# A change to a kernel

A Trainium2 kernel in raw Bass. Each change is traced through the code before it is run; then its result is given, and at the end why.

## The inputs

From the reference program:

~~~python
kernel_name = 'mk_perceiver_d2_seqx_r2_e4c3b0'
~~~

The reference program's inputs, by name, type and shape:

~~~text
x: float32 [1, 512, 512]
ctx_1024: float32 [1, 8192, 512]
mask_BxS2_bk0: bool [1, 8192]
mask_Bx1xSxS2_ik1: int32 [1, 1, 512, 8192]
L0_xattn_Wq: float32 [512, 512]
L0_xattn_bq: float32 [512]
L0_xattn_Wkv: float32 [1024, 512]
L0_xattn_bkv: float32 [1024]
L0_xattn_qn_w: float32 [32]
L0_xattn_qn_b: float32 [32]
L0_xattn_kn_w: float32 [32]
L0_xattn_kn_b: float32 [32]
L0_xattn_Wo: float32 [512, 512]
L0_xattn_bo: float32 [512]
L0_attn_w_qkv: float32 [512, 1536]
L0_attn_b_qkv: float32 [1536]
L0_attn_w_out: float32 [512, 512]
L0_attn_b_out: float32 [512]
L0_ffn_router: float32 [512, 8]
L0_ffn_W1: float32 [8, 512, 2048]
L0_ffn_W2: float32 [8, 2048, 512]
L1_xattn_Wq: float32 [512, 512]
L1_xattn_bq: float32 [512]
L1_xattn_Wk: float32 [512, 512]
L1_xattn_bk: float32 [512]
L1_xattn_Wv: float32 [512, 512]
L1_xattn_bv: float32 [512]
L1_xattn_Wo: float32 [512, 512]
L1_xattn_bo: float32 [512]
L1_attn_cantor_coords: float32 [1024]
L1_attn_Wq: float32 [512, 512]
L1_attn_Wk: float32 [512, 512]
L1_attn_Wv: float32 [512, 512]
L1_attn_Wo: float32 [512, 512]
L1_attn_bo: float32 [512]
L1_ffn_Wg: float32 [512, 8]
L1_ffn_W1: float32 [8, 512, 1024]
L1_ffn_W2: float32 [8, 1024, 512]
~~~

## The kernel

This version passes the check below. Parts that the changes do not touch are left out, as marked.

~~~python
from contextlib import ExitStack
import numpy as np
import concourse.bass as bass
from concourse import mybir
F32 = mybir.dt.float32
BF16 = mybir.dt.bfloat16
I32 = mybir.dt.int32
U8 = mybir.dt.uint8
ALU = mybir.AluOpType
ACT = mybir.ActivationFunctionType
AX = mybir.AxisListType
P = 128
D = 512
T = 512
NQ = T // P
DC = D // P
# ... lines 17 to 72 left out
class Attention:
    def __init__(self, name, wq, wk, wv, wo, bo, fixed=None, count=None, norm=False, row_mask=False,
# ... lines 75 to 78 left out
        self.norm = norm
        self.row_mask = row_mask
# ... lines 81 to 84 left out
        if fixed is not None:
# ... lines 86 to 89 left out
        self.order = list(range(KT_))[::-1] if fixed == 0 else list(range(KT_))
        self.bq, self.bk, self.bv = [f"{name}_b{x}" if name != "L1a" else "zero" for x in "qkv"]
class Chip:
    pass
def blocks_to_do(eng, m, L):
    if L.fixed is not None:
        return 1
    return eng.value_load(m.CTL[0:1, L.count:L.count + 1], min_val=0, max_val=NB)
UNWAITED = []
def wait_alone(eng, sem, value):
    eng.wait_ge(sem, value)
    eng.sem_inc(UNWAITED[0], 1)
def to_raise(m, loops, further={}):
# ... lines 103 to 105 left out
    m.raises += [(sem, 1 + further.get(sem, 0)) for sem in fresh]
    return 1
def raise_all(nc, m):
# ... lines 109 to 111 left out
    for sem, amount in raises:
        nc.gpsimd.sem_inc(sem, amount)
def one(j):
    return slice(j, j + 1) if isinstance(j, int) else bass.ds(j, 1)
def first_iterations(nc, i):
    return nc.s_assert_within(i, 0, NB // 4 - 1, skip_runtime_bounds_check_because="inside If(i < NB // 4)")
def active_loop(eng, n, body, also=None):
    with eng.Fori(0, NB // 4) as group:
        with eng.If(group * 4 < n):
            with eng.Fori(0, 4) as j:
# ... lines 122 to 124 left out
                if also is not None:
                    also(i)
def over_blocks(eng, L, n, body):
    if L.fixed is not None:
# ... lines 129 to 131 left out
def active_blocks(nc, m, tag, count):
# ... lines 133 to 136 left out
    class Parts:
# ... lines 138 to 149 left out
        def vector(dve):
# ... lines 151 to 164 left out
            v.tensor_scalar(LST, m.ramp[0:NB, 1:NB + 1], POS, F, ALU.is_equal, ALU.mult).then_inc(steps_done, 1)
# ... lines 166 to 169 left out
        def tensor(pe):
# ... lines 171 to 176 left out
            t.matmul(m.bank[3][0:1, 1:1 + NB], m.index[0:NB, 0:1], LST, start=True, stop=True).then_inc(products_done, 1)
    return Parts
def unmasked_blocks(nc, m, tag, unmasked, count):
    steps_done, products_done = m.sem(tag + "_dve"), m.sem(tag + "_pe")
    F, POS, LST, RF = m.small[0:NB, 80:81], m.small[0:NB, 82:83], m.small[0:NB, 84:84 + NB], m.small[:, 116:120]
    class Parts:
        listed, listed_at = steps_done, 12
        @staticmethod
        def vector(dve):
# ... lines 186 to 195 left out
            v.tensor_scalar(m.RN[:, :], m.RA[:, :], NEG, None, ALU.mult).then_inc(steps_done, 1)
            v.tensor_scalar(m.RNROW[:, :], m.RAROW[:, :], NEG, None, ALU.mult).then_inc(steps_done, 1)
# ... lines 198 to 202 left out
            v.tensor_scalar(LST, m.ramp[0:NB, 1:NB + 1], POS, F, ALU.is_equal, ALU.mult).then_inc(steps_done, 1)
# ... lines 204 to 207 left out
        def tensor(pe):
# ... lines 209 to 223 left out
            t.matmul(m.bank[3][0:1, 1:1 + NB], m.index[0:NB, 0:1], LST, start=True, stop=True).then_inc(products_done, 1)
    return Parts
def normalised_rows(nc, m, tag):
    steps_done, std_ready, transposed, copied = m.sem(tag + "_ln"), m.sem(tag + "_ln_sqrt"), m.sem(tag + "_ln_tr"), m.sem(tag + "_ln_xnt")
    ST, MV, SD = m.small[:, 0:24], m.small[:, 24:32], m.small[:, 32:36]
    class Parts:
        ready = copied
        @staticmethod
        def vector(dve):
# ... lines 233 to 243 left out
            for t in range(NQ):
                v.tensor_scalar(m.XN[:, t, :], m.X[:, t, :], MV[:, 2 * t:2 * t + 1], SD[:, t:t + 1],
                                ALU.subtract, ALU.mult).then_inc(steps_done, 1)
# ... lines 247 to 269 left out
def normalised_tiles(nc, m, n, turned):
# ... lines 271 to 273 left out
    class Parts:
        ready = copied
        @staticmethod
        def vector(dve, q):
# ... lines 278 to 286 left out
            v.tensor_scalar(m.XN[:, q, :], m.X[:, q, :], MV[:, 2 * q:2 * q + 1], SD[:, q:q + 1],
                            ALU.subtract, ALU.mult).then_inc(steps_done, 1)
# ... lines 289 to 306 left out
def centre(dve, v, W, MW, centred, x):
    Wg = W[:, :, x * P:(x + 1) * P].rearrange("p c (h f) -> p c h f", f=HD)
    mean = MW[:, DC * G * x:DC * G * (x + 1)].rearrange("p (c h) -> p c h", h=G)
    v.tensor_reduce(mean, Wg, AX.X, ALU.add).then_inc(centred, 1)
    dve.wait_ge(centred, 3 * x + 1)
    v.tensor_scalar(mean, mean, 1.0 / HD, None, ALU.mult).then_inc(centred, 1)
    dve.wait_ge(centred, 3 * x + 2)
    v.tensor_tensor(Wg, Wg, mean.unsqueeze(3).to_broadcast([P, DC, G, HD]), ALU.subtract).then_inc(centred, 1)
def rows(g, n=HD):
    return slice(HD * g, HD * g + n)
def row_maxima(nc, m, L):
    n = L.name + "_max"
    dyn, norm = L.fixed is None, L.norm
    N = normalised_rows(nc, m, n) if dyn and not L.keys_begun else None
    U = unmasked_blocks(nc, m, n + "_blocks", m.UNMASKED[:, :, :], L.lists) if L.lists is not None else None
    S = active_blocks(nc, m, n + "_active", L.count) if L.first else None
    keys_centred = m.sem(n + "_wk_centred", norm)
    whole = dyn and not L.row_mask
    counting = norm
    wq_loaded, wv_loaded = m.sem(n + "_wq", norm), m.sem(n + "_wv", not L.keys_begun)
    steps_done, centred = m.sem(n + "_dve"), m.sem(n + "_centred", norm)
    q_projected, q_read = m.sem(n + "_qproj"), m.sem(n + "_qread")
    biases_read, query_ready = (m.sem(n + x, norm) for x in ("_bmean", "_qfull"))
    q_variance, q_root, q_inverse, q_spread, q_scaled = (m.sem(n + x, norm) for x in ("_qvar", "_qroot", "_qrstd", "_qspread", "_qscaled"))
    zeroed, slots_cleared, slots_zeroed = m.sem(n + "_zeroed", dyn), m.sem(n + "_slots", L.fixed == 0), m.sem(n + "_parts_zero")
    if not dyn:
        m.bias_loaded = m.sem(n + "_parts")
    m.fresh = []
    context_loaded, values_context = m.sem(n + "_ctx", dyn), m.sem(n + "_ctxv", dyn)
    mask_loaded, k_projected, k_read = m.sem(n + "_mask"), m.sem(n + "_kproj"), m.sem(n + "_kread")
# ... lines 337 to 342 stand in the diff
    keys_stored = [m.sem(f"{n}_kstored{c}", dyn) for c in range(DC)]
    count_loaded, counted = [m.sem(f"{n}_count_mask{u}", counting) for u in range(4)], m.sem(n + "_counted", counting)
    NS = DC * NQ
    QF = m.QF
    KSRC, VSRC = (m.CT, m.CTV) if dyn else (m.XNT, m.XNT)
    NK = DC + 1 if norm else DC
    values_list = [("v", kb, d) for kb in range(KT_) for d in range(DC)]
    beside, beside_last = ([("k", c, d) for c in range(DC) for d in range(DC)] + values_list), values_list
    if not dyn:
        beside_last = [(x, c, d) for c in range(1, DC) for x in "kq" for d in range(DC)] + values_list
    def after_quad(k, todo, first=0):
        k, n = k - first, NS - first
        return todo[k * len(todo) // n:(k + 1) * len(todo) // n] if k >= 0 else []
    VAR_AFTER, INVERSE_AFTER, SPREAD_AFTER = 8, (9, 10), 11
    order = list(range(NS))
    if norm:
        order.insert(SPREAD_AFTER + 1, "spread")
    NPAIR = 2 * len(order)
    PRE = 2 if norm else 0
    begun = L.keys_begun
# ... lines 363 to 368 stand in the diff
    def first_pair(i):
        return i * NPAIR + PRE + B
    def chunk_scored(i, c):
        return first_pair(i) + 2 * (order.index(c * NQ + NQ - 1) + 1)
    def spread_pair(i):
        return first_pair(i) + 2 * order.index("spread")
    def value_bank(kb):
        return m.bank[7 - kb % 2] if dyn else m.bank[6 + kb % 2]
    def block_of(eng, j):
        at = slice(L.count + 1 + j, L.count + 2 + j) if isinstance(j, int) else bass.ds(j + (L.count + 1), 1)
        return bass.ds(eng.value_load(m.CTL[0:1, at], min_val=0, max_val=NB - 1), 1)
    class Parts:
        @staticmethod
        def sync(sp):
            if S:
                sp.wait_ge(S.listed, S.listed_at)
            nb = blocks_to_do(sp, m, L)
            def load_context(j, t, sem):
                sp.dma_start(t[:, :, :], m.d["ctx"][block_of(sp, j)].rearrange("a p c k -> (a p) c k")).then_inc(sem, 16)
            def load_mask(j):
                b = block_of(sp, j)
                if L.row_mask:
                    sp.dma_start(m.MI[:, :, :], m.d["mask_q"][b].rearrange("a p t k -> (a p) t k")).then_inc(mask_loaded, 16)
                else:
                    sp.dma_start(m.KMW[:, :], m.d["keymask"][b].to_broadcast([P, KB // 4])).then_inc(mask_loaded, 16)
            def keep_keys(j, c):
                wait_alone(sp, keys_final, j * DC + c + 1 + B)
                sp.dma_start(m.KSAVE[one(j), :, c, :].rearrange("a p n -> (a p) n"), m.KF[:, c, :]).then_inc(keys_stored[c], 16)
# ... lines 397 to 399 left out
            if dyn and not begun:
# ... lines 401 to 405 left out
            if dyn and not begun:
                load_mask(0)
            for t, src, sem in ((m.WQ, L.wq, wq_loaded), (m.WV, L.wv, wv_loaded)):
                if not begun and (dyn or t is m.WV):
                    sp.dma_start(t[:, :, :], m.d[src].rearrange("(c p) n -> p c n", p=P)).then_inc(sem, 16)
            if not dyn:
                sp.dma_start(m.MB[:, :, :], m.d["biases"][L.fixed, 0]).then_inc(mask_loaded, 16)
# ... lines 413 to 415 left out
                    sp.wait_ge(m.bias_loaded, 16 * BIAS_PARTS[L.fixed])
                    sp.dma_start(m.XS[:, :], m.d["zeros"].to_broadcast(list(m.XS.shape))).then_inc(slots_cleared, 16)
                    sp.wait_ge(slots_cleared, 16)
                return nb
            sp.wait_ge(k_projected, DC + B)
            with sp.If(nb > 1):
                load_context(1, m.CT, context_loaded)
            if begun:
                with sp.If(nb < 2):
                    load_context(0, m.CT, context_loaded)
            sp.wait_ge(q_projected, DC)
            load_context(0, m.CTV, values_context)
            for c in range(DC):
                keep_keys(0, c)
            def load_counted(i):
                with sp.If(i < NB // 4):
                    i4 = first_iterations(nc, i)
                    wait_alone(sp, counted, i * 4 * NQ + B)
                    for u in range(4):
                        sp.dma_start(m.COUNT[u], m.d["mask_q"][bass.ds(i4 * 4 + u, 1)].rearrange("a p t k -> (a p) t k")).then_inc(count_loaded[u], 16)
            def body(i):
# ... lines 437 to 443 stand in the diff
                        load_context(i + 2, m.CT, context_loaded)
                    keep_values(i, 0)
                    keep_values(i, 1)
                    for c in range(DC - 1):
                        keep_keys(i + 1, c)
                    keep_values(i, 2)
                    keep_values(i, 3)
                    with sp.If(i + 2 < nb):
                        load_context(i + 1, m.CTV, values_context)
                    keep_keys(i + 1, DC - 1)
            def count_rest(i):
                with sp.If(i >= nb):
                    load_counted(i)
            active_loop(sp, nb, body, count_rest if counting else None)
            for sem in values_stored + keys_stored:
                wait_alone(sp, sem, nb * 16 + B)
            return nb
        @staticmethod
        def tensor(pe):
            if S:
                S.tensor(pe)
            t = nc.tensor
            def project_keys(j, x, d):
                bank = m.bank[6 + x % 2] if dyn else m.bank[6]
                if x == 0 and norm and isinstance(j, int):
                    pe.wait_ge(first_context[d], 16 + B)
                if d == 0:
                    if x == 0 and dyn and not (norm and isinstance(j, int)):
                        pe.wait_ge(context_loaded, j * 16 + 16 + B)
                        if not isinstance(j, int):
                            pe.wait_ge(v_read, (j - 1) * KT_ + B)
                    if dyn:
                        pe.wait_ge(k_read, j * NK + max(0, x - 1) + B)
                    elif x:
                        pe.wait_ge(k_read, x)
                n0 = T // 2 if x == 0 and not dyn else 0
                last = t.matmul(bank[:, n0:], m.WK[:, d, x * P:(x + 1) * P], KSRC[:, d, n0:], start=d == 0, stop=d == DC - 1)
                if d == DC - 1:
                    last.then_inc(k_projected, 1)
            def project_queries(c, d):
# ... lines 484 to 488 left out
                n0 = T // 2 if c == 0 and not dyn else (NQ - 1) * P if c < 2 and begun else 0
# ... lines 490 to 492 left out
            def variances(j):
                pe.wait_ge(k_read, j * NK + DC - 1 + B)
# ... lines 495 to 498 left out
            def project_values(i, kb, d, keys_before, tokens):
                if d == 0:
                    if kb == 0:
                        if tokens is m.CTV and dyn:
                            pe.wait_ge(values_context, i * 16 + 16 + B)
                        if tokens is m.CT:
# ... lines 505 to 507 left out
                        pe.wait_ge(k_read, keys_before * NK - (NK - DC) + B)
                    elif kb == 1:
                        if dyn:
                            pe.wait_ge(k_read, keys_before * NK + B)
# ... lines 512 to 518 left out
            def spread(j, before, at):
                pe.wait_ge(inverse_ready, j * 4 + 4 + B)
                for half in range(2):
                    pe.wait_ge(scores_taken, before + max(0, 2 * at - 2 + half))
                    for e in range(2):
                        c = 2 * half + e
                        last = t.matmul(m.pair[(2 * at + half) % 3][:, e, :], m.head_rows[rows(c), :], m.RSTD[rows(c), :],
                                        start=True, stop=True)
                    last.then_inc(scores_ready, 1)
            def quad(i, at, k):
                c, q = k // NQ, k % NQ
                k0, k1 = L.keys_of[q]
                if q == 0:
                    pe.wait_ge(query_ready if norm else q_read, c + 1)
                    pe.wait_ge(keys_final if dyn else k_read, i * DC + c + 1 + B)
                for half in range(2):
                    pe.wait_ge(scores_taken, first_pair(i) + max(0, 2 * at - 2 + half))
                    for e in range(2):
                        g = 2 * half + e
                        last = t.matmul(m.pair[(2 * at + half) % 3][:, e, k0:k1], QF[rows(g), c, q * P:(q + 1) * P],
                                        m.KF[rows(g), c, k0:k1], start=True, stop=not whole)
                    if not whole:
                        last.then_inc(scores_ready, 1)
                if not whole:
                    return
                if k == 0:
                    pe.wait_ge(bias_ready, i + 1 + B)
                for half in range(2):
                    for e in range(2):
                        g = 2 * half + e
                        last = t.matmul(m.pair[(2 * at + half) % 3][:, e, :], m.PICK[rows(g, 4), :], m.KEYROW[rows(g, 4), :],
                                        start=False, stop=True)
                    last.then_inc(scores_ready, 1)
# ... lines 552 to 554 left out
            def scores(i, ahead):
                for at, k in enumerate(order if ahead else range(NS)):
                    if k == "spread":
                        spread(i + 1, first_pair(i), at)
# ... lines 559 to 608 left out
            if not begun:
# ... lines 610 to 618 left out
            if norm:
                pe.wait_ge(inverse_ready, 4 + B)
                for half in range(2):
                    for e in range(2):
                        c = 2 * half + e
                        last = t.matmul(m.pair[1 + half][:, e, :], m.head_rows[rows(c), :], m.RSTD[rows(c), :], start=True, stop=True)
                    last.then_inc(scores_ready, 1)
                pe.wait_ge(k_read, NK + B)
# ... lines 627 to 630 left out
            else:
                pe.wait_ge(centred, 3 * DC)
                project_queries(3, 0)
                pe.wait_ge(scores_taken, PRE + B)
# ... lines 635 to 639 left out
            if not begun:
# ... lines 641 to 645 left out
            def body(i):
                with pe.If(i + 1 < nb):
                    scores(i, True)
                with pe.If(i + 1 >= nb):
                    if begun:
# ... lines 651 to 656 left out
        def scalar(act, at_last):
# ... lines 658 to 666 left out
            def keys(j, c):
                if dyn:
                    act.wait_ge(keys_final, j * DC + B)
                act.wait_ge(k_projected, j * NK + c + 1 + B)
# ... lines 671 to 674 left out
                a.activation((m.KW if dyn else m.KF)[:, c, :], bank, ACT.Identity, bias=b).then_inc(k_read, 1)
            def key_roots(j):
                act.wait_ge(k_projected, j * NK + DC + 1 + B)
                a.activation(m.RSTD, m.bank[6], ACT.Sqrt, bias=m.EPS[:, :]).then_inc(k_read, 1)
            def finish_keys(j, c, free):
                act.wait_ge(scores_taken, (B if free is None else spread_pair(free)) + c // 2 + 1)
                act.wait_ge(keys_stored[c], j * 16 + B)
                if free is not None:
                    act.wait_ge(scores_ready, chunk_scored(free, c))
                a.activation(m.KF[:, c, :], m.KW[:, c, :], ACT.Identity, bias=m.vec("kn_b")[:, 0:1],
                             scale=m.vec("kn_w")[:, 0:1]).then_inc(keys_final, 1)
# ... lines 686 to 713 left out
                return nb
            if not begun:
                act.wait_ge(steps_done, 6)
                keys(0, 0)
                N.root(act)
                for c in range(1, DC - 1):
                    keys(0, c)
                N.copies(act)
                keys(0, DC - 1)
                key_roots(0)
                squared_query(0)
                squared_query(1)
                query_roots(0)
                finish_keys(0, 0, None)
                finish_keys(0, 1, None)
                finish_keys(0, 2, None)
                squared_query(2)
                finish_keys(0, 3, None)
                finish_query(0)
                finish_query(1)
                squared_query(3)
# ... lines 735 to 743 stand in the diff
                    masked(i)
                def count_one(u):
                    if counting:
                        with act.If(i < NB // 4):
                            count(first_iterations(nc, i), u)
                with act.If(i + 1 < nb):
                    keys(i + 1, 0)
                    keys(i + 1, 1)
                    count_one(0)
                    keys(i + 1, 2)
                    count_one(1)
                    keys(i + 1, 3)
                    if norm:
                        key_roots(i + 1)
                    count_one(2)
                    values(i, 0)
                    values(i, 1)
                    if norm:
                        for c in range(DC - 1):
                            finish_keys(i + 1, c, i)
                    values(i, 2)
# ... lines 765 to 774 left out
            def count_four(i):
                with act.If(i >= nb):
                    with act.If(i < NB // 4):
                        for u in range(4):
                            count(first_iterations(nc, i), u)
            active_loop(act, nb, body, count_four if counting else None)
            return nb
        @staticmethod
        def gpsimd(pool):
            g = nc.gpsimd
            if S:
                pool.wait_ge(q_projected, DC)
            g.memset(m.NMX, 0.0).then_inc(slots_zeroed, 1)
            pool.wait_ge(slots_zeroed, 1)
            g.memset(m.NMX.rearrange("p (a w) -> p a w", w=HD)[:, :, 3:4], 1.0).then_inc(slots_zeroed, 1)
            if not dyn:
                return 1
            if begun:
                pool.wait_ge(scores_taken, 2 + PRE + B)
            for c in range(DC):
                g.memset(m.PSUMS[c], 0.0).then_inc(zeroed, 1)
            g.memset(m.OACC[:, :, :], 0.0).then_inc(zeroed, 1)
# ... lines 797 to 816 stand in the diff
        def vector(dve, at_last):
            if S:
                S.vector(dve)
            nb = blocks_to_do(dve, m, L)
            v = nc.vector
            def invert(j, part):
                dve.wait_ge(k_read, j * NK + DC + 1 + B)
                s = m.RSTD[:, P * part:P * part + P]
                v.reciprocal(s, s).then_inc(inverse_ready, 1)
            def scale(before, at):
                for half in range(2):
# ... lines 828 to 841 stand in the diff
                dve.wait_ge(mask_loaded, i * 16 + 16 + B)
                v.tensor_scalar(m.KEYROW, m.KM[:, 0:KB], m.mask_factor, m.mask_offset, ALU.mult, ALU.add).then_inc(bias_ready, 1)
            def scale_query(c):
                dve.wait_ge(q_spread, c + 1)
# ... lines 846 to 854 stand in the diff
                    dve.wait_ge(bias_ready, i + 1 + B)
                else:
                    dve.wait_ge(mask_loaded, 16)
                for at, k in enumerate(order if ahead else range(NS)):
                    if k == "spread":
                        scale(first_pair(i), at)
                        continue
                    c, q = k // NQ, k % NQ
                    k0, k1 = L.keys_of[q]
                    for half in range(2):
                        h = G * c + 2 * half
                        at_pair = first_pair(i) + 2 * at + half
                        pair = m.pair[(2 * at + half) % 3]
                        if whole:
# ... lines 869 to 874 stand in the diff
                        for e in range(2):
                            mx = m.MX[:, H * q + h + e:H * q + h + e + 1]
                            last = v.tensor_tensor_reduce(m.JUNK[:, 2 * half + e, k0:k1], pair[:, e, k0:k1], bias, 1.0, mx,
                                                          ALU.add, ALU.max, mx)
                        last.then_inc(scores_taken, 1)
                    if norm and k == 0:
                        with dve.If(i < 1):
                            scale_query(2)
                            scale_query(3)
                    if ahead and norm and k in INVERSE_AFTER:
                        for part in range(2):
                            invert(i + 1, 2 * INVERSE_AFTER.index(k) + part)
                if whole:
                    dve.wait_ge(scores_taken, first_pair(i) + 2 * (len(order) if ahead else NS))
                    v.tensor_tensor(m.MX[:, :], m.MX[:, :], m.MXW[:, :], ALU.max).then_inc(maxima_done, 1)
                    wait_alone(dve, maxima_done, i + 1 + B)
            v.memset(m.MX[:, :], LOWEST).then_inc(steps_done, 1)
            if norm:
                v.memset(m.EPS[:, :], 1e-6).then_inc(steps_done, 1)
                dve.wait_ge(S.vectors, 16)
                for b in ("qn_w", "qn_b"):
                    v.tensor_scalar(m.vec(b), m.vec(b), SCALE, None, ALU.mult).then_inc(steps_done, 1)
# ... lines 897 to 899 left out
            elif not dyn:
                v.tensor_scalar(m.vec(L.bq), m.vec(L.bq), SCALE, None, ALU.mult).then_inc(steps_done, 1)
            else:
                v.tensor_scalar(m.RAROWS[:, :], m.RAROW[:, :], SCALE, None, ALU.mult).then_inc(steps_done, 1)
            if not dyn:
# ... lines 905 to 908 left out
                dve.wait_ge(scores_taken, 2 * NS)
                return nb
            if not begun:
# ... lines 912 to 919 left out
                N.vector_copies(dve)
            if norm:
                for part in range(4):
                    invert(0, part)
                def invert_query(first):
                    dve.wait_ge(q_root, first + 2 + first // 2 + 1)
                    s = m.RSTDQ[HD * first:HD * (first + 2), :]
                    v.reciprocal(s, s).then_inc(q_inverse, 1)
                for half in range(2):
                    dve.wait_ge(scores_ready, B + half + 1)
                    s = m.KW[:, 2 * half:2 * half + 2, :]
                    v.tensor_tensor(s, s, m.pair[1 + half], ALU.mult).then_inc(scores_taken, 1)
                invert_query(0)
                scale_query(0)
                scale_query(1)
                key_bias(0)
                invert_query(2)
            else:
                dve.wait_ge(steps_done, 2)
                for c in range(DC):
                    dve.wait_ge(q_projected, c + 1)
# ... lines 941 to 947 stand in the diff
                    return
                with dve.If(i + 1 < nb):
                    maxima(i, True)
# ... lines 951 to 956 stand in the diff
            return nb
    A = Chip()
    A.parts = Parts
    A.slots_zeroed, A.zeroed, A.context_loaded = slots_zeroed, zeroed, context_loaded
    A.v_projected, A.v_read, A.mask_summed, A.bias_ready = v_projected, v_read, mask_summed, bias_ready
    A.B, A.slots_cleared = B, slots_cleared
    A.first_loads = S.first_loads if S else None
    return A
def shifts(nc, m, L, A):
    n = L.name
    steps_done, transposed, summed, flags_written = (
        m.sem(n + x, used) for x, used in (("_shift_dve", True), ("_shift_tr", True), ("_shift_sums", L.row_mask), ("_shift_flags", L.row_mask)))
    even_written, odd_written = m.sem(n + "_shift_even"), m.sem(n + "_shift_odd")
    R = m.small[:, 0:64]
    parts = m.NMX.rearrange("p (a w) -> p a w", w=HD)
    class Parts:
        flags, flags_at = flags_written, 3
        @staticmethod
        def ready(pe, c):
            pe.wait_ge(odd_written if c % 2 else even_written, c // 2 + 1)
        @staticmethod
        def vector(dve):
            v = nc.vector
            dve.wait_ge(A.slots_zeroed, 2)
            v.tensor_scalar(parts[:, :, 0], m.MX[:, :], -1.0, None, ALU.mult).then_inc(steps_done, 1)
            dve.wait_ge(steps_done, 1)
            v.scalar_tensor_tensor(R, m.MX[:, :], -1.0, parts[:, :, 0], ALU.mult, ALU.subtract).then_inc(steps_done, 1)
# ... lines 984 to 1008 left out
        def tensor(pe, values_read, masks_summed):
            t = nc.tensor
            if L.row_mask:
                pe.wait_ge(steps_done, 1)
                pe.wait_ge(A.mask_summed, masks_summed)
                t.matmul(m.bank[0][0:1, 0:NQ * NB], m.ones[:, 0:1], m.SUMS[:, :, :], start=True, stop=True).then_inc(summed, 1)
            pe.wait_ge(steps_done, 4)
            pe.wait_ge(A.v_read, values_read)
# ... lines 1017 to 1022 left out
def project_out(nc, m, L, router_loaded, weights_loaded):
# ... lines 1024 to 1032 left out
    class Parts:
# ... lines 1034 to 1039 left out
        def tensor(pe, sum_taken, sums, added_up, additions):
# ... lines 1041 to 1048 left out
            for half in HALVES:
                pe.wait_ge(inverted, 1 + (half is HALVES[1]))
                for c in range(DC):
                    for g in range(G):
                        last = t.matmul(m.bank[SPREAD[c]][rows(g), half], m.chunk_rows[rows(g), rows(c)], INV[rows(g), half],
# ... lines 1054 to 1060 left out
            def logits(q):
                if router_loaded is None:
# ... lines 1063 to 1069 left out
            if router_loaded is not None:
# ... lines 1071 to 1086 left out
            if weights_loaded is not None:
# ... lines 1088 to 1091 left out
            if weights_loaded is not None:
# ... lines 1093 to 1113 left out
        def vector(dve):
            v = nc.vector
            dve.wait_ge(denominators, 1)
            for half in HALVES:
                v.reciprocal(INV[:, half], m.bank[0][:, half]).then_inc(inverted, 1)
            for c in range(DC):
                dve.wait_ge(spread, DC + c + 1)
                v.tensor_tensor(m.OACC[:, c, :], m.OACC[:, c, :], m.bank[SPREAD[c]], ALU.mult).then_inc(normalised, 1)
# ... lines 1122 to 1127 left out
            if router_loaded is not None:
                dve.wait_ge(logits_done, NQ)
    return Parts
def weighted_values(nc, m, L, weights, A):
    M = shifts(nc, m, L, A)
# ... lines 1133 to 1135 left out
    dyn = L.fixed is None
    mask_loaded, bias_ready, sum_zeroed = m.sem(n + "_mask", dyn), m.sem(n + "_bias", dyn), m.sem(n + "_zeroed", L.fixed == 1)
    scores_ready, exp_ready, product_done, sum_taken, added_up = (m.sem(n + x) for x in ("_scores", "_exp", "_product", "_psum", "_acc"))
    keys_loaded = [m.sem(f"{n}_keys{c}", dyn) for c in range(DC)]
    steps = [(c, k) for c in range(DC) for k in range(KT_)]
    NS = len(steps)
    kt = L.order
    whole = dyn and not L.row_mask
    NROW = 4 if whole else 3
    B = to_raise(m, dyn, {product_done: NP - 1, sum_taken: NP - 1, added_up: 1})
    BP, BA = (B + NP - 1, B + 1) if dyn else (0, 0)
    O = project_out(nc, m, L, *((None, next_loaded) if dyn else (next_loaded, None)))
    def tile_free(i, s):
        return i * NS + s - NP + 1 + BP if dyn else max(0, s - NP + 1)
    class Parts:
        @staticmethod
        def sync(sp, nb):
            def load_mask(at):
                b = sp.value_load(m.CTL[0:1, bass.ds(at + L.count, 1)], min_val=0, max_val=NB - 1)
                if L.row_mask:
                    sp.dma_start(m.MI[:, :, :], m.d["mask_k"][bass.ds(b, 1)].rearrange("a p t k -> (a p) t k")).then_inc(mask_loaded, 16)
                else:
                    sp.dma_start(m.KMW[:, :], m.d["keymask"][bass.ds(b, 1)].to_broadcast([P, KB // 4])).then_inc(mask_loaded, 16)
            def load_keys(block, c):
                sp.dma_start(m.KF[:, c, :], m.KSAVE[one(block), :, c, :].rearrange("a p n -> (a p) n")).then_inc(keys_loaded[c], 16)
                sp.dma_start(m.V[:, :, c * P:(c + 1) * P],
# ... lines 1162 to 1168 stand in the diff
                if L.row_mask:
                    sp.wait_ge(product_done, KT_ + BP)
            else:
                sp.wait_ge(A.v_projected, KT_)
            O.load_output_weights(sp)
            for to, src in weights:
                sp.dma_start(to[:, :, :], m.d[src].rearrange("(c p) n -> p c n", p=P)).then_inc(next_loaded, 16)
            if L.fixed == 0:
                sp.dma_start(m.YS[:, :], m.d["zeros"].to_broadcast(list(m.YS.shape))).then_inc(slots_cleared, 16)
                sp.wait_ge(slots_cleared, 16)
            if not dyn:
                sp.wait_ge(next_loaded, 16 * len(weights))
                return
            def body(i):
                with sp.If(i + 1 < nb):
                    wait_alone(sp, bias_ready, i * KT_ + KT_ + B)
                    load_mask(i + 1)
                    for c in range(DC):
                        wait_alone(sp, product_done, i * NS + (c + 1) * KT_ + BP)
                        load_keys(i, c)
            active_loop(sp, nb, body)
            sp.wait_ge(next_loaded, 16 * len(weights))
        @staticmethod
        def tensor(pe, nb):
# ... lines 1193 to 1207 left out
            def scores(i, s, flag):
                c, k = steps[s]
                q0, q1 = L.queries_of[kt[k]]
                if c == 0 and dyn:
                    pe.wait_ge(bias_ready, i * KT_ + k + 1 + B)
# ... lines 1213 to 1230 left out
                for g in range(G):
                    if not biases and g % 2 == 0:
                        pe.wait_ge(exp_ready, i * (2 * NS) + max(0, 2 * s - 2 + g // 2) + B)
                    t.matmul(out(g), m.KF[rows(g), c, ks], m.QF[rows(g), c, q0:q1], start=not biases, stop=False)
                if L.row_mask:
# ... lines 1236 to 1239 left out
                for g in range(G):
                    last = t.matmul(out(g), stationary[rows(g, NROW), :], m.SHIFT[rows(g, NROW), c, q0:q1], start=False, stop=True)
                    if g % 2:
                        last.then_inc(scores_ready, 1)
            def masked(i):
                if not L.row_mask:
                    return None
                return pe.value_load(m.CTL[0:1, slice(C_M, C_M + 1) if isinstance(i, int) else bass.ds(i + C_M, 1)], min_val=0, max_val=1)
# ... lines 1248 to 1256 left out
            M.tensor(pe, nb * KT_ + A.B, nb * NQ + A.B)
            if not dyn:
                pe.wait_ge(m.bias_loaded, 16 * BIAS_PARTS[L.fixed])
            if L.row_mask:
# ... lines 1261 to 1274 left out
        def scalar(act, nb):
            a = nc.scalar
            def exponentials(i, s):
# ... lines 1278 to 1281 left out
                for half in range(2):
                    act.wait_ge(scores_ready, (i * NS + s) * 2 + half + 1 + B)
                    a.activation(m.PE_[:, s % NP, 2 * half:2 * half + 2, q0:q1], m.pair[(2 * s + half) % 3][:, :, q0:q1],
# ... lines 1285 to 1295 left out
        def vector(dve, nb):
            v = nc.vector
            def bias(i, kb):
                dve.wait_ge(mask_loaded, i * 16 + 16 * L.row_mask + B)
                if L.row_mask:
                    v.scalar_tensor_tensor(m.MBK[:, kb, :], m.MI[:, kb, :], 1.0, m.RNROW[:, :],
                                           ALU.is_equal, ALU.mult).then_inc(bias_ready, 1)
                else:
                    ks = slice(kb * P, (kb + 1) * P)
                    v.tensor_scalar(m.KEYROW[:, ks], m.KM[:, ks], m.mask_factor, m.mask_offset,
                                    ALU.mult, ALU.add).then_inc(bias_ready, 1)
# ... lines 1307 to 1336 left out
            if L.row_mask:
                M.vector_flags(dve, nb)
            M.vector_copies(dve)
            if dyn:
                for kb in range(1, KT_):
                    bias(0, kb)
                dve.wait_ge(A.zeroed, DC + 1)
# ... lines 1344 to 1349 left out
def attention(nc, m, L, weights, then=None):
    A = row_maxima(nc, m, L)
    W = weighted_values(nc, m, L, weights, A)
    counts_free = m.sem(L.name + "_left", then is not None)
# ... lines 1354 to 1356 left out
    first, second, third = A.parts, W.parts, then(A, W) if then else None
    if A.first_loads:
        A.first_loads(nc.sync)
    raise_all(nc, m)
    if third:
        nc.gpsimd.sem_inc(counts_free, 1)
# ... lines 1363 to 1392 left out
def mixture(nc, m, tag, w1, w2, F, RS, probs, relu2, A, W, following=None, result=None):
# ... lines 1394 to 1406 left out
    unstored = 16 if result is not None else 0
    B = to_raise(m, True, {output_stored: unstored})
# ... lines 1409 to 1435 left out
    XE = m.KF[:, :, :].rearrange("p c n -> p (c n)")[:, 0:DC * RS].rearrange("p (c n) -> p c n", n=RS)
# ... lines 1437 to 1448 left out
    class Parts:
        @staticmethod
        def vector(dve):
# ... lines 1452 to 1458 left out
            if probs:
# ... lines 1460 to 1465 left out
                do(v.tensor_tensor(r3(LG), r3(LG), bc(AA), ALU.mult))
# ... lines 1467 to 1469 left out
            v.tensor_tensor(TIED, rivals[:, :, :, 0:E - 1], own[:, :, :, 0:E - 1], ALU.is_equal).then_inc(steps_done, 1)
            do(v.tensor_tensor(ABOVE, rivals, own, ALU.is_gt))
            do(v.tensor_tensor(TIED, TIED, earlier, ALU.mult))
# ... lines 1473 to 1478 left out
            for k in range(2):
                do(v.tensor_tensor(T2, LG, ONE[k], ALU.mult))
# ... lines 1481 to 1484 left out
            def one_hot(e, q):
                do(v.tensor_scalar(HOT[:, e, q, :], m.wide_ramp[:, 0:RS], RK[:, E * q + e:E * q + e + 1],
                                   SM[:, E * q + e:E * q + e + 1], ALU.is_equal, ALU.mult))
# ... lines 1488 to 1507 left out
            do(v.tensor_scalar(T1[:, 0:E], m.bank[3][:, E:2 * E], float(RS), float(RS * (E - 1)), ALU.mult, ALU.add))
# ... lines 1509 to 1517 left out
            do(v.scalar_tensor_tensor(r3(RK), ramp8, float(RS), r3(RK), ALU.mult, ALU.add))
            do(v.scalar_tensor_tensor(T1[:, 0:E], m.ramp[:, 0:E], -float(RS), T1[:, 0:E], ALU.mult, ALU.add))
            do(v.tensor_tensor(r3(T2), r3(T2), T1[:, 0:E].unsqueeze(1).to_broadcast([P, NQ, E]), ALU.mult))
            do(v.tensor_tensor(RK, RK, T2, ALU.add))
            for k in range(2):
                do(v.tensor_tensor(T2, RK, ONE[k], ALU.mult))
# ... lines 1524 to 1526 left out
            if probs:
# ... lines 1528 to 1530 left out
                do(v.tensor_tensor(GW[:, :, 0], MM[0], BB, ALU.mult))
                do(v.tensor_tensor(GW[:, :, 1], MM[1], BB, ALU.mult))
            else:
# ... lines 1534 to 1537 left out
                do(v.tensor_tensor(GW[:, :, 1], AA, BB, ALU.mult))
            def shares_of_last():
                do(v.tensor_scalar(LB, LB, float(RS), float(RS * (E - 1)), ALU.mult, ALU.add))
                do(v.tensor_scalar(REL, m.GS[:, :], LB, None, ALU.subtract))
                for q in range(NQ):
                    j = 2 * q
                    do(v.tensor_scalar(SHARE[:, q * P:(q + 1) * P], m.ramp[:, :], REL[:, j:j + 1], m.GW[:, j:j + 1],
                                       ALU.is_equal, ALU.mult))
                    do(v.tensor_scalar(SHARE1, m.ramp[:, :], REL[:, j + 1:j + 2], m.GW[:, j + 1:j + 2],
                                       ALU.is_equal, ALU.mult))
                    do(v.tensor_tensor(SHARE[:, q * P:(q + 1) * P], SHARE[:, q * P:(q + 1) * P], SHARE1, ALU.add))
                do(v.scalar_tensor_tensor(m.GW[:, :], REL, 0.0, m.GW[:, :], ALU.is_lt, ALU.mult))
                m.mark["shared"] = m.steps
            def add_gathered(q):
                for k in range(2):
# ... lines 1553 to 1556 left out
                    v.scalar_tensor_tensor(m.X[:, q, :], GY[:, j, :], m.GW[:, j:j + 1], m.X[:, q, :],
                                           ALU.mult, ALU.add).then_inc(x_added, 1)
            nr = dve.value_load(m.CTL[0:1, C_NR:C_NR + 1], min_val=0, max_val=NR)
            with dve.Fori(0, NR) as i:
                with dve.If(i < nr):
                    for k in range(NF):
                        out = HS[:, 4 * k:4 * k + 4, :].rearrange("p (a b) n -> p a (b n)", a=2)
                        ex = EX[:, k % 2]
                        if relu2:
# ... lines 1566 to 1568 left out
                            v.tensor_tensor(out, ex, ex, ALU.mult).then_inc(hidden_copied, 1)
                        else:
                            dve.wait_ge(activated, i * NF + k + 1 + B)
                            v.tensor_tensor(out, ex, hidden[k % 2], ALU.mult).then_inc(hidden_copied, 1)
# ... lines 1573 to 1575 left out
                    if result is not None:
# ... lines 1577 to 1589 left out
            if result is not None:
# ... lines 1591 to 1595 left out
        def sync(sp):
# ... lines 1597 to 1605 left out
            if following:
                b = bass.ds(sp.value_load(m.CTL[0:1, following.count + 1:following.count + 2], min_val=0, max_val=NB - 1), 1)
                sp.dma_start(KSRC[:, :, :], m.d["ctx"][b].rearrange("a p c k -> (a p) c k")).then_inc(next_loaded, 16)
                for t, src in ((m.WK, following.wk), (m.WQ, following.wq), (m.WV, following.wv)):
                    if t is m.WV:
# ... lines 1611 to 1624 left out
            if following:
                b = bass.ds(sp.value_load(m.CTL[0:1, following.count + 1:following.count + 2], min_val=0, max_val=NB - 1), 1)
                sp.wait_ge(next_keys, DC)
                sp.dma_start(m.MI[:, :, :], m.d["mask_q"][b].rearrange("a p t k -> (a p) t k")).then_inc(next_loaded, 16)
                sp.wait_ge(next_loaded, 80)
            if result is not None:
# ... lines 1631 to 1635 left out
        def gpsimd(pool):
            pool.wait_ge(steps_done, m.mark["slots"])
            if W.cleared:
                pool.wait_ge(A.slots_cleared, 16)
# ... lines 1640 to 1656 left out
        def scalar(act):
# ... lines 1658 to 1668 left out
            with act.Fori(0, NR) as i:
                with act.If(i < nr):
# ... lines 1671 to 1682 left out
                    if result is not None:
# ... lines 1684 to 1692 left out
                    if result is None:
# ... lines 1694 to 1700 left out
            if following:
                act.wait_ge(tokens_copied, nr + B)
                for c in range(DC):
                    act.wait_ge(next_keys, c + 1)
                    nc.scalar.activation(m.KF[:, c, :], m.bank[NEXT[c]], ACT.Identity,
# ... lines 1706 to 1716 left out
        def tensor(pe):
# ... lines 1718 to 1755 left out
            with pe.Fori(0, NR) as i:
                with pe.If(i < nr):
# ... lines 1758 to 1770 left out
                    with pe.If(i >= 1):
                        with pe.If(i + 1 < nr):
                            transposes(i + 1)
                        if result is not None:
# ... lines 1775 to 1794 left out
                    if result is not None:
# ... lines 1796 to 1827 left out
def build(nc, d, out):
    with ExitStack() as ctx:
# ... lines 1830 to 1835 left out
        def sem(name, used=True):
            if not used:
                return None
            m.open_sems.append(nc.alloc_semaphore(name=name))
            m.fresh.append(m.open_sems[-1])
            return m.open_sems[-1]
        def layer_done():
            m.left_sems, m.open_sems = m.open_sems, []
        m.sem = sem
# ... lines 1845 to 1847 left out
        m.KF, m.CT, m.V = sb("KF", [P, DC, KB]), sb("CT", [P, DC, KB]), sb("V", [P, KT_, D])
# ... lines 1849 to 1853 left out
        m.KW, m.SQ = (big(k).rearrange("p (c n) -> p c n", c=DC) for k in (0, 1))
# ... lines 1855 to 1865 left out
        m.MI, m.MB = m.MASK[:, 0].bitcast(I32), m.MASK[:, 1]
# ... lines 1867 to 1877 left out
        m.RA, m.RN, m.WR = sb("RA", [P, NQ]), sb("RN", [P, NQ]), sb("WR", [P, DC, E])
# ... lines 1879 to 1884 left out
        m.ident, m.gmean, m.before, m.upto, m.ones, m.ramp, m.rows, m.chunk_cols, m.head_cols, m.head_rows, m.chunk_rows = (
            tiles[k] for k in CONST)
        at = CONST.index("ramp")
        m.wide_ramp = m.CON[:, at:at + 2, :].rearrange("p k n -> p (k n)")[:, 0:P + HD]
        m.fold, m.index, m.pick = m.rows[:, HD:2 * HD], m.rows[:, 2 * HD:2 * HD + 1], m.rows[:, 2 * HD + 1:2 * HD + 2]
        m.earlier = m.rows[:, 2 * HD + 4:2 * HD + 4 + E * (E - 1)]
        m.mask_factor, m.mask_offset = m.rows[:, 2 * HD + 2:2 * HD + 3], m.rows[:, 2 * HD + 3:2 * HD + 4]
        m.vec = lambda name: m.VT[:, VEC.index(name), :]
# ... lines 1893 to 1898 left out
        UNWAITED[:] = [nc.alloc_semaphore(name="unwaited")]
# ... lines 1900 to 1902 left out
        L1x = Attention("L1x", "L1x_wq", "L1x_wk", "L1x_wv", "L1x_wo", 2, count=C_N1, row_mask=True, keys_begun=True)
        def first_mixture(A, W):
            return mixture(nc, m, "L0f", "L0f_w1", "L0f_w2", 2048, P + HD, False, False, A, W, following=L1x)
# ... lines 1906 to 1910 left out
        def second_mixture(A, W):
            return mixture(nc, m, "L1f", "L1f_w1", "L1f_w2", 1024, P, True, True, A, W, result=out)
# ... lines 1913 to 1961 left out
~~~

## The check

Each version is built for the chip and then run in the instruction-level simulator with its race detector on. The run must end, and the outputs must be finite and agree with the reference within bounds. A version can fail by a data race, a semaphore race, a deadlock, NaN or inf, wrong values, a read of memory that it has not written, or a refusal by the build. The simulator fills memory that was never written with NaN and refuses most reads of bytes that still belong to an earlier tile.

## Change 1, to the kernel above

~~~diff
--- before.py
+++ after.py
@@ -337,6 +337,7 @@
     v_projected, v_read = m.sem(n + "_vproj"), m.sem(n + "_vread")
     scores_ready, scores_taken, bias_ready = m.sem(n + "_scores"), m.sem(n + "_taken"), m.sem(n + "_bias", dyn)
     squared, inverse_ready, keys_final = m.sem(n + "_sq", norm), m.sem(n + "_rstd", norm), m.sem(n + "_kfull", dyn)
+    first_bias = m.sem(n + "_first_bias", L.row_mask)
     maxima_done, mask_summed = m.sem(n + "_block", whole), m.sem(n + "_summed", L.row_mask)
     first_context = [m.sem(f"{n}_ctx_first{d}", norm) for d in range(DC)]
     values_stored = [m.sem(f"{n}_vstored{kb}", dyn) for kb in range(KT_)]
@@ -363,6 +364,8 @@
     further = {sem: 16 for sem in values_stored}
     if norm:
         further[context_loaded] = 16
+    if L.row_mask:
+        further[bias_ready] = NQ
     if begun:
         further.update({mask_loaded: 16, context_loaded: 16, k_projected: DC, k_read: DC, keys_final: DC})
     B = to_raise(m, dyn, further)
@@ -437,7 +440,7 @@
                 if counting:
                     load_counted(i)
                 with sp.If(i + 1 < nb):
-                    wait_alone(sp, bias_ready, i + 1 + B)
+                    wait_alone(sp, bias_ready, (i + 1) * (NQ if L.row_mask else 1) + B)
                     load_mask(i + 1)
                     wait_alone(sp, k_projected, i * NK + NK + DC + B)
                     with sp.If(i + 2 < nb):
@@ -735,9 +738,11 @@
                 query_roots(2)
                 finish_query(2)
                 finish_query(3)
+            if L.row_mask:
+                act.wait_ge(first_bias, NQ)
             def masked(i):
-                act.wait_ge(bias_ready, i + 1 + B)
                 for q in range(NQ):
+                    act.wait_ge(bias_ready, i * NQ + q + 1 + B)
                     a.activation(m.SQ[:, q, :], m.MB[:, q, :], ACT.Copy, accum_out=m.SUMS[:, q, one(i)]).then_inc(mask_summed, 1)
             def body(i):
                 if L.row_mask:
@@ -797,20 +802,30 @@
             if S:
                 pool.wait_ge(S.listed, S.listed_at)
             nb = blocks_to_do(pool, m, L)
-            def copy_keys(j, free):
+            def copy_keys(j, free, c):
+                pool.wait_ge(k_read, j * NK + c + 1 + B)
+                pool.wait_ge(keys_stored[c], j * 16 + B)
+                if free is not None:
+                    pool.wait_ge(scores_ready, chunk_scored(free, c))
+                pool.sem_inc(UNWAITED[0], 1)
+                g.tensor_copy(m.KF[:, c, :], m.KW[:, c, :]).then_inc(keys_final, 1)
+            def row_bias(j, free, q):
+                if q == 0:
+                    pool.wait_ge(mask_loaded, j * 16 + 16 + B)
+                pool.wait_ge(mask_summed, free * NQ + q + 1 + B)
+                wait_alone(pool, scores_taken, first_pair(free) + 2 * (order.index((DC - 1) * NQ + q) + 1))
+                g.tensor_scalar(m.MB[:, q, :], m.MI[:, q, :], 1.0, m.RN[:, q:q + 1], ALU.is_equal, ALU.mult).then_inc(bias_ready, 1)
+            if not norm and not begun:
                 for c in range(DC):
-                    pool.wait_ge(k_read, j * NK + c + 1 + B)
-                    pool.wait_ge(keys_stored[c], j * 16 + B)
-                    if free is not None:
-                        pool.wait_ge(scores_ready, chunk_scored(free, c))
-                    pool.sem_inc(UNWAITED[0], 1)
-                    g.tensor_copy(m.KF[:, c, :], m.KW[:, c, :]).then_inc(keys_final, 1)
-            if not norm and not begun:
-                copy_keys(0, None)
+                    copy_keys(0, None, c)
             if not norm:
                 def body(i):
                     with pool.If(i + 1 < nb):
-                        copy_keys(i + 1, i)
+                        for c in range(DC - 1):
+                            copy_keys(i + 1, i, c)
+                        for q in range(NQ if L.row_mask else 0):
+                            row_bias(i + 1, i, q)
+                        copy_keys(i + 1, i, DC - 1)
                 active_loop(pool, nb, body)
             return nb
         @staticmethod
@@ -828,14 +843,10 @@
                     dve.wait_ge(scores_ready, before + 2 * at + half + 1)
                     s = m.KW[:, 2 * half:2 * half + 2, :]
                     v.tensor_tensor(s, s, m.pair[(2 * at + half) % 3], ALU.mult).then_inc(scores_taken, 1)
-            def row_bias(i):
-                if not isinstance(i, int):
-                    dve.wait_ge(scores_taken, first_pair(i))
-                    dve.wait_ge(mask_summed, i * NQ + B)
-                dve.wait_ge(mask_loaded, i * 16 + 16 + B)
+            def first_row_bias():
+                dve.wait_ge(mask_loaded, 16 + B)
                 for q in range(NQ):
-                    last = v.tensor_scalar(m.MB[:, q, :], m.MI[:, q, :], 1.0, m.RN[:, q:q + 1], ALU.is_equal, ALU.mult)
-                last.then_inc(bias_ready, 1)
+                    v.tensor_scalar(m.MB[:, q, :], m.MI[:, q, :], 1.0, m.RN[:, q:q + 1], ALU.is_equal, ALU.mult).then_inc(first_bias, 1)
             def key_bias(i):
                 if not isinstance(i, int):
                     dve.wait_ge(scores_taken, first_pair(i))
@@ -846,9 +857,7 @@
                 v.tensor_tensor(QF[:, c, :], QF[:, c, :], m.bank[2 + c], ALU.mult).then_inc(q_scaled, 1)
             def maxima(i, ahead):
                 if L.row_mask:
-                    with dve.If(i >= 1):
-                        row_bias(i)
-                    dve.wait_ge(bias_ready, i + 1 + B)
+                    pass
                 elif dyn:
                     with dve.If(i >= 1):
                         key_bias(i)
@@ -869,6 +878,8 @@
                             dve.wait_ge(scores_ready, at_pair + 1)
                             v.tensor_reduce(m.MXW[:, H * q + h:H * q + h + 2], pair, AX.X, ALU.max).then_inc(scores_taken, 1)
                             continue
+                        if L.row_mask and c == 0 and half == 0:
+                            dve.wait_ge(bias_ready, i * NQ + q + 1 + B)
                         dve.wait_ge(scores_taken, first_pair(i) + max(0, 2 * at + half - 1))
                         wait_alone(dve, scores_ready, at_pair + 1)
                         bias = m.MB[:, q, k0:k1]
@@ -941,7 +952,7 @@
                     v.scalar_tensor_tensor(QF[:, c, :], m.bank[c % 2], m.vec(L.bq)[:, c:c + 1],
                                            m.RAROWS[:, :], ALU.add, ALU.mult).then_inc(q_read, 1)
                     if c == 1:
-                        row_bias(0)
+                        first_row_bias()
             def body(i):
                 if not norm:
                     maxima(i, True)
@@ -951,6 +962,8 @@
                 with dve.If(i + 1 >= nb):
                     maxima(i, False)
                     at_last(dve)
+            if L.row_mask:
+                dve.wait_ge(first_bias, NQ)
             active_loop(dve, nb, body)
             if not whole:
                 wait_alone(dve, scores_taken, first_pair(nb))
@@ -1162,7 +1175,7 @@
                              m.VSAVE[one(block), :, :, c * P:(c + 1) * P].rearrange("a p k n -> (a p) k n")).then_inc(keys_loaded[c], 16)
             if dyn:
                 if L.row_mask:
-                    wait_alone(sp, A.bias_ready, nb + A.B)
+                    wait_alone(sp, A.bias_ready, nb * NQ + A.B)
                     load_mask(nb)
                 wait_alone(sp, A.context_loaded, nb * 16 + A.B)
                 wait_alone(sp, A.v_projected, nb * KT_ + A.B)
~~~

### Trace

1. The diff, hunk by hunk.
 - A new semaphore `first_bias` exists when `L.row_mask`. It is created after `m.fresh = []`.
 - `further[bias_ready] = NQ` is set for the row-mask layer.
 - SP waits `(i + 1) * NQ + B` on `bias_ready` before `load_mask(i + 1)`, which writes `MI`.
 - ACT waits `first_bias >= NQ` once, then `bias_ready` per quarter q before reading `MB[:, q, :]`.
 - Pool's `copy_keys` takes one c. A new Pool `row_bias` reads `MI` and `RN`, writes `MB[:, q, :]` and increments `bias_ready`. It sits between key copies 2 and 3.
 - DVE's `row_bias` becomes `first_row_bias`, which increments `first_bias` four times.
 - `maxima` loses the in-loop bias and its wait. A per-q wait on `bias_ready` comes before the first reduce of each q at c = 0.
 - DVE waits `first_bias >= NQ` before the loop.
 - The second pass waits `nb * NQ + A.B`.

2. Which layer is concerned? `L1x` has `row_mask=True, keys_begun=True`, a count and no `norm`. So `dyn` holds, `begun` holds, `counting` is False, `NK = DC = 4`, `PRE = 0` and `NQ = 4`. `to_raise` appends `(sem, 1 + further.get(sem, 0))` for `sem in fresh` and returns 1, so B = 1. `bias_ready` thus starts at 1 + 4 = 5, and `mask_loaded` at 1 + 16 = 17.

3. Do the `bias_ready` counts fit in the consumers? For block 0, q = 0..3 waits for 2, 3, 4, 5, and the raise alone meets all of them. For block 1, Pool's increments take the value to 6, 7, 8, 9, and the waits are 4 + q + 2 = 6..9. For block i the q-th Pool increment gives 5 + 4(i − 1) + q + 1 = 4i + q + 2, equal to the wait. The last total is 5 + 4(nb − 1) = 4nb + 1, equal to `nb * NQ + A.B`. The arithmetic agrees; block 0's protection now rests wholly on `first_bias`.

4. Does every reader and overwriter of block 0 go through `first_bias`? The readers of `MB` are ACT and DVE, and each has a wait on it. `MI` is read by `first_row_bias` on DVE and is overwritten by SP's `load_mask(1)`. SP has no wait on `first_bias` in the diff.

5. SP by hand for i = 0 with nb > 1. After the loads of the prologue come `sp.wait_ge(q_projected, DC)`, `load_context(0, m.CTV, ...)` and `keep_keys(0, c)`. The last waits `keys_final >= c + 2`, at most 5, and the raise of 1 + DC = 5 already meets it. In the body, `wait_alone(sp, bias_ready, (0 + 1) * 4 + 1)` asks for 5, which the raise also meets. Then `load_mask(1)` issues a DMA into the whole of `MI`.

6. Could `q_projected >= 4` order that DMA after DVE's four reads of `MI`? DVE processes c = 0, 1, then `first_row_bias()`, then c = 2, 3. It reads the projections from `m.bank[c % 2]`. The fourth projection into bank 1 needs bank 1 free, which is `q_read` of c = 1. That increment belongs to the instruction issued before `first_row_bias`. So PE may finish c = 3 while DVE is still in the bias. The exact waits of `project_queries` are among the lines left out, but no printed bank reuse requires a later DVE step. The other SP waits do not order it either: the prologue's `k_projected` wait, for `DC + B` = 5, is met by the raise of 1 + DC, and `keep_values` and the body's `k_projected` wait come after `load_mask`.

7. Was this closed before? The old wait was `i + 1 + B` = 2 with `bias_ready` starting at 1, so it needed DVE's own increment on the last `tensor_scalar`. The change moved that increment to `first_bias` and pre-paid `bias_ready`. The DMA write of `MI` and DVE's reads of `MI` are now unordered. The Trainium skill describes the engines as independent processors tied only by semaphores, so nothing else holds the DMA back.

8. Does the `first_bias` count hold? It is appended to `m.fresh` after the reset, as are `first_context` and `values_stored`, whose waits all carry `+ B`. It therefore receives a raise of 1. The waits `first_bias >= NQ` carry no B: 1 + 3 increments already make 4. ACT may pass before the fourth `tensor_scalar` has written `MB[:, 3, :]`. ACT's q = 3 wait, `bias_ready >= 5`, is met by the raise. ACT's read of `MB[:, 3, :]` is thus ordered with three writes, not the fourth. The lines of `to_raise` left out could filter the list, but its printed line raises all of `fresh`. DVE's own wait has the same shortfall, and the Vector engine page warns that a same-engine read after a write still needs a semaphore.

9. Pool's new instruction: `g.tensor_scalar` with int32 `MI`, fp32 `MB` and a `[P, 1]` scalar `RN`, all in SBUF, so the rule against PSUM on GpSimd is respected. `MB` for block i + 1 waits on `mask_summed >= 4i + q + 2`, which is ACT's read of q in block i. It also waits on `scores_taken` through quad (3, q) of block i, DVE's last read of that slice. That overwrite is ordered. `mask_loaded >= 16j + 17` for j = 1 is 33, exactly the second load.

10. Deadlock? Pool's copies c = 0..2 precede the bias. The bias waits on scores of block i, which need keys of block i. ACT's `masked(i)` needs bias of block i. SP's mask load of i + 1 needs bias of block i and precedes its later waits. `copy_keys(i + 1, i, 3)` comes last, and chunk 3 of block i + 1 needs it. No cycle appears in the printed lines.

11. For block i >= 1, SP's wait 4(i + 1) + 1 needs Pool's fourth increment of that block, so later `MI` overwrites are ordered. The second pass's `load_mask(nb)` is ordered in the same way when nb > 1.

12. Weighing: the build should accept the operands and the loops should end. Two unordered pairs remain around block 0: SP's DMA into `MI` against DVE's reads, and ACT's read of `MB[:, 3, :]` against DVE's fourth write. Timing may leave the values right, but the race detector is expected to report unordered accesses first. A semaphore complaint is less likely, because the raise precedes the layer's use as for the other raised semaphores. The forecast is a data race.

Verdict before the run: it fails with a data race (chance of passing: 4 in 100).

### Result

The version failed with a semaphore race.

~~~text
SemaphoreRace: Activation (I-8253) waits for semaphore $169 L1x_max_first_bias >= 4, which can be met by Pool (I-5844) (incremented it to 1), DVE (I-5886) (incremented it to 2), DVE (I-5887) (incremented it to 3), DVE (I-5888) (incremented it to 4) and also by DVE (I-5886) (incremented it to 2), DVE (I-5887) (incremented it to 3), DVE (I-5888) (incremented it to 4), DVE (I-5889) (incremented it to 5): on hardware the wait may pass after either.
~~~

## Trying a fix

Step 8 found the count in the message: with `B` = 1, Pool's raise plus I-5886 to I-5888 gives 4, and I-5889 gives 5. Both `first_bias` waits need `+ B`. Step 5's unordered load of `MI` needs SP's own wait.

~~~diff
--- before.py
+++ after.py
@@ -431,4 +431,6 @@
             for c in range(DC):
                 keep_keys(0, c)
+            if L.row_mask:
+                wait_alone(sp, first_bias, NQ + B)
             def load_counted(i):
                 with sp.If(i < NB // 4):
@@ -740,5 +742,5 @@
                 finish_query(3)
             if L.row_mask:
-                act.wait_ge(first_bias, NQ)
+                act.wait_ge(first_bias, NQ + B)
             def masked(i):
                 for q in range(NQ):
@@ -964,5 +966,5 @@
                     at_last(dve)
             if L.row_mask:
-                dve.wait_ge(first_bias, NQ)
+                dve.wait_ge(first_bias, NQ + B)
             active_loop(dve, nb, body)
             if not whole:
~~~

Each wait now asks for 5, which only the raise and all four DVE increments supply. SP passes its wait before the loop, so both `load_mask(1)` and a second-pass load with `nb` = 1 follow DVE's reads of `MI`. DVE's first bias needs nothing that SP issues later, so no cycle appears. The remaining risk is an ordering on Pool's new path or in a left-out line that the first message hid. Chance of passing: 85 in 100.

The patched version passed the check.

The pass confirms the three edits together; the patched version was not run on a chip. They cure the count at both waits. No run tested SP's wait alone, and that `MI` was unordered rests partly on the left-out waits of `project_queries`, so the second fault stays likely. Pool's in-loop bias, the aim of the change, is kept. SP gives up only entering its loop before DVE's first bias is written.

## Why change 1 failed

A wait for at least a count is safe against an increment that it did not count when that increment is ordered after the wait, or after the increments that were counted; otherwise the wait is ambiguous if that increment can take the place of a counted one. The message gives two sets that meet ACT's wait: Pool's raise with DVE's first three increments, and DVE's four without the raise. DVE's fourth increment is not ordered after the wait, and the second set shows that the raise is not ordered before DVE's increments, so the fourth is not ordered after all that the first set counts.

Before change 1 the same data was protected by `bias_ready`, raised only to 1: the waits for `i + 1 + B`, 2 at block 0, needed the increment on DVE's last `tensor_scalar`.

A chip is exposed too. ACT may pass before the fourth `tensor_scalar` writes `m.MB[:, 3, :]`, and its later wait for q = 3, `bias_ready >= 5`, is already met by the raise of 1 + NQ. The skill page says engines are ordered only by semaphores. How often ACT would read early is not run.

The trace in hindsight. Step 12 chose wrongly: "A semaphore complaint is less likely, because the raise precedes the layer's use as for the other raised semaphores." Step 8 already held the deciding count. The comparison assumed that the raise comes first and that this makes the wait safe; the message's second set leaves the raise out, so the detector finds no such order. The printed waits on the other raised semaphores add `+ B`, so their threshold counts the raise in; here a raise replaces one DVE increment. The missing order on ACT's read, which step 12 weighed as a data race, is a consequence of this ambiguous wait.

The second fault, found in steps 5 to 7, SP's `load_mask(1)` against DVE's reads of `MI`, was not named by the message, so it is likely rather than shown. The patched version does not have it: SP waits for `first_bias` to reach `NQ + B` before its loop.

To carry over. When a change adds a semaphore, check whether its place of creation puts it in a list that is raised beforehand, and compare the wait with all its increments. A threshold below that total is a semaphore race when different subsets can meet it and the increments left over are ordered neither after the wait nor after those counted.
